# A change to a kernel

A Trainium2 kernel in raw Bass. Each change is traced through the code before it is run; then its result is given, and at the end why.

## The inputs

From the reference program:

~~~python
kernel_name = 'mk_conv_preact_d1_conv_nchw512_r2_c320a2'
_drawn_inputs = setup_inputs
def setup_inputs(seed: int=0):
    np.random.seed(seed)
    _w = jnp.asarray
    def _rec_inputs():
        import jax
        import jax.numpy as jnp
        _gk = jax.random.key(seed)
        x = -9.26e-05 + 0.9999 * jax.random.normal(jax.random.fold_in(_gk, 1), (32, 256, 48, 48), jnp.float32)
        return x
    x = _rec_inputs()
    def _L0_conv_setup():
        import jax, jax.numpy as jnp
        import numpy as np
        K = 3
        M = 4
        key = jax.random.key(seed)
        ks = jax.random.split(key, 10)
        N, C, H, W = (32, 256, 48, 48)
        Cm = C // M
        P = 256
        sc = 0.05
        x = jax.random.normal(ks[0], (N, C, H, W), jnp.float32)
        Wc = jax.random.normal(ks[1], (Cm, C), jnp.float32) * sc
        bc = jax.random.normal(ks[2], (Cm,), jnp.float32) * sc
        Wkk = jax.random.normal(ks[3], (K * K,), jnp.float32) * sc
        bkk = jax.random.normal(ks[4], (K * K,), jnp.float32) * sc
        Wck = jax.random.normal(ks[5], (Cm, 2), jnp.float32) * sc
        bck = jax.random.normal(ks[6], (Cm,), jnp.float32) * sc
        b_ad = jax.random.normal(ks[7], (Cm,), jnp.float32) * sc
        Wf = jax.random.normal(ks[8], (P, Cm), jnp.float32) * sc
        bf = jax.random.normal(ks[9], (P,), jnp.float32) * sc
        return {'x': x, 'Wc': Wc, 'bc': bc, 'Wkk': Wkk, 'bkk': bkk, 'Wck': Wck, 'bck': bck, 'b_ad': b_ad, 'Wf': Wf, 'bf': bf}
    _L0_conv_all = _L0_conv_setup()
    _L0_conv_in = {k: v for k, v in _L0_conv_all.items() if k in ('Wc', 'bc', 'Wkk', 'bkk', 'Wck', 'bck', 'b_ad', 'Wf', 'bf')}
    del _L0_conv_all
    return {'x': x, 'L0_conv_Wc': _L0_conv_in['Wc'], 'L0_conv_bc': _L0_conv_in['bc'], 'L0_conv_Wkk': _L0_conv_in['Wkk'], 'L0_conv_bkk': _L0_conv_in['bkk'], 'L0_conv_Wck': _L0_conv_in['Wck'], 'L0_conv_bck': _L0_conv_in['bck'], 'L0_conv_b_ad': _L0_conv_in['b_ad'], 'L0_conv_Wf': _L0_conv_in['Wf'], 'L0_conv_bf': _L0_conv_in['bf']}
def setup_inputs(seed=0):
    import zlib
    import numpy as np
    out = dict(_drawn_inputs(seed))
    spreads = {}
    factors = {'L0_conv_bc': 4.168,
     'L0_conv_Wkk': 64.0,
     'L0_conv_bkk': 8.0,
     'L0_conv_b_ad': 8.0,
     'L0_conv_bf': 4.329}
    for name, (base, spread) in spreads.items():
        noise = np.random.default_rng([zlib.crc32(name.encode()), seed]).standard_normal(out[name].shape)
        drawn = base * np.exp(spread * noise) if base else spread * noise
        out[name] = jnp.asarray(drawn.astype(out[name].dtype))
    for name, factor in factors.items():
        out[name] = (out[name] * factor).astype(out[name].dtype)
    return out
~~~

## The kernel

This version passes the check below. Parts that the changes do not touch are left out, as marked.

~~~python
from contextlib import ExitStack
import numpy as np
import concourse.bass as bass
import concourse.mybir as mybir
from concourse.alu_op_type import AluOpType as ALU
ACT = mybir.ActivationFunctionType
F32 = mybir.dt.float32
F16 = mybir.dt.float16
BF16 = mybir.dt.bfloat16
I32 = mybir.dt.int32
AX = mybir.AxisListType
P = 128
HALVES = 2
SIDE = 48
PIX = SIDE * SIDE
C = P * HALVES
CM = 64
K = 3
TAPS = K * K
TERMS = 3
BLOCK = SIDE // K
GROUP = 8
EPS = 1e-5
HROWS = SIDE // 2
HPIX = HROWS * SIDE
CHUNKS = 3
CROWS = HROWS // CHUNKS
CPIX = CROWS * SIDE
MAIN_ROWS = 10
MAIN = MAIN_ROWS * SIDE
REST_ROWS = HROWS - 2 * MAIN_ROWS
REST = REST_ROWS * SIDE
STACK_ROWS = 2 * (REST_ROWS + 1)
LEFT = 2
PITCH = LEFT + SIDE + 2
RING = 7
AHEAD = 5
MEAN, NEG = TAPS, TAPS + 1
FEATS = TAPS + 2
SQ = FEATS
STATS = FEATS + 1
ROOM = 16
HPAD = HPIX + ROOM
XN_BOUND = 136.0
F16_SAFE = 30000.0
EXPONENT_BITS = 0x7F800000
BANK = 512
CONV_BANKS = (0, 1)
F_BANK = 2
STATS_BANK = 7
KK_AT = 16
SHARED_AT = 32
SHARED = 4
OUT_UNITS = ((0, 0, 5), (0, 1, 2), (0, 2, 5), (1, 0, 2), (1, 2, 5), (1, 1, SHARED))
AIDED = (0, 3)
DIRECT = (1, 2, 4, 5)
LAST_UNITS = ((0, 2, 2), (1, 2, 5), (0, 0, 2), (0, 1, 5), (1, 0, 0), (1, 1, SHARED))
LAST_AIDED = 2
EARLY = 2
UNAIDED = 1
PIECES = ((0, MAIN, 0), (MAIN, MAIN, HPAD + REST), (2 * MAIN, REST, 2 * MAIN))
def count(images, add, per=1):
    return images * per + add
def wait(eng, sem, images, add=0, per=1):
    if count(images, add, per) > 0:
        eng.wait_ge(sem, count(images, add, per))
CONST_COLS = {
    "wc_t": HALVES * CM,
    "wf_t": HALVES * P,
    "bc": 1,
    "b_ad": 1,
    "bf": HALVES,
# ... lines 73 to 79 left out
def build(nc, x, consts, out):
    N = x.shape[0]
    assert N > RING
    ctx = ExitStack()
    with ctx:
        def sb(name, shape, dt=F32):
            return ctx.enter_context(nc.sbuf_tensor(name, shape, dt))
        def sem(name):
            return ctx.enter_context(nc.semaphore(name))
        const = sb("const", [P, sum(CONST_COLS.values())])
        first = dict(zip(CONST_COLS, np.cumsum([0, *CONST_COLS.values()]).tolist()))
        def part(name):
            return const[:, first[name]:first[name] + CONST_COLS[name]]
# ... lines 93 to 95 left out
        wft = part("wf_t").rearrange("p (t o) -> p t o", t=HALVES)
# ... lines 97 to 103 left out
        X = sb("X", [P, RING * HALVES * 2 * HPAD + 2 * BLOCK * SIDE])
# ... lines 105 to 122 left out
        Y = sb("Y", [P, 2, HPIX])
        ps = ctx.enter_context(nc.psum_tensor("ps", [P, 8, BANK], F32))
# ... lines 125 to 136 left out
        neg_ready = sem("neg_ready")
        squares = sem("squares")
        var_ready = sem("var_ready")
        feats_read = sem("feats_read")
        std_ready = sem("std_ready")
        norm_step = sem("norm_step")
        wcn_ready = sem("wcn_ready")
        relu_ready = sem("relu_ready")
        gains_ready = sem("gains_ready")
# ... lines 146 to 149 left out
        f_evac = sem("f_evac")
# ... lines 151 to 153 left out
        rest_mm = sem("rest_mm")
        y_main = sem("y_main")
        y_last = sem("y_last")
        y_rest = sem("y_rest")
# ... lines 158 to 160 left out
        added = sem("added")
        xd = x.rearrange("n (p t) f -> n p t f", t=HALVES)
        od = out.rearrange("n (p t) f -> n p t f", t=HALVES)
        DYN_STEPS, NORM_STEPS, UNITS = 4, 3, len(OUT_UNITS)
        def inside(i):
            return 0 <= i < N
        def half(u, t):
            return (u * HALVES + t) * 2 * HPAD
        def pixels(u, t):
            at = half(u, t)
            return X[:, at:at + 2 * HPAD].rearrange("p (s f) -> p s f", s=2)[:, :, 0:HPIX]
        def wait_loaded(eng, u, lap, t):
            eng.wait_ge(loaded[u][t], (lap + 1) * 16)
        def squares_known(n):
            return 2 * n + 2 if n <= EARLY else n + EARLY + 3
        def means_known(n):
            return 2 * n + 1 if n <= EARLY + 1 else squares_known(n - 1)
        def aided(n, k):
            return n >= UNAIDED and k in AIDED
        def results(n, k):
            if n < UNAIDED:
                return UNITS * n + k + 1
            before = UNITS * UNAIDED + len(DIRECT) * (n - UNAIDED)
            return before + (DIRECT.index(k) + 1 if n < N - 1 else k + 1 - (k > LAST_AIDED))
        def evacuations(n, k):
            return len(AIDED) * (n - UNAIDED) + (AIDED.index(k) + 1 if n < N - 1 else 1)
        def wait_left(eng, n, k):
            if aided(n, k):
                eng.wait_ge(evacuated, evacuations(n, k))
            else:
                eng.wait_ge(result, results(n, k))
        def wait_last_left(eng, k):
            if k == LAST_AIDED:
                eng.wait_ge(evacuated, evacuations(N - 1, k))
            else:
                eng.wait_ge(result, results(N - 1, k))
        def unit_out(u, t, piece):
            _, width, at = PIECES[piece]
            at += half(u, t)
            pitch = width if piece < 2 else width + ROOM
            return X[:, at:at + 2 * pitch].rearrange("p (b f) -> p b f", b=2)[:, :, 0:width]
        def unit_banks(bank):
            if bank == SHARED:
                return (SHARED, STATS_BANK), SHARED_AT
            return (bank, bank + 1), 0
        def unit_psum(piece, bank):
            (a, b), at = unit_banks(bank)
            return ps[:, a:b + 1:b - a, at:at + PIECES[piece][1]]
        def rest_bank(n):
            return 5 if n == 0 else 4 if n == N - 1 else 3
        def unit_lone(t):
            return lone[:, t, :].rearrange("p (b f) -> p b f", b=2)
        block = ctx.enter_context(nc.Block())
        @block.sync
        def _(sp):
            def load(n, t):
                u, lap = n % RING, n // RING
                wait(sp, stored[u][t], lap, per=16)
                sp.dma_start(pixels(u, t), xd[n, :, t, :].rearrange("p (s f) -> p s f", s=2)) \
                    .then_inc(loaded[u][t], 16)
            def store(n, t):
                sp.wait_ge(result, results(n, 2 if t == 0 else 5))
                if aided(n, 3 * t):
                    sp.wait_ge(added, evacuations(n, 3 * t))
                sp.dma_start(od[n, :, t, :].rearrange("p (s f) -> p s f", s=2), pixels(n % RING, t)) \
                    .then_inc(stored[n % RING][t], 16)
            def store_last(k):
                t, piece, _ = LAST_UNITS[k]
                _, width, _ = PIECES[piece]
                at = (0, PIX - 2 * MAIN, 2 * MAIN)[piece]
                if k == LAST_AIDED:
                    sp.wait_ge(added, evacuations(N - 1, k))
                else:
                    wait_last_left(sp, k)
                sp.dma_start(od[N - 1, :, t, at:at + 2 * width].rearrange("p (b f) -> p b f", b=2),
                             unit_out((N - 1) % RING, t, piece)).then_inc(stored[(N - 1) % RING][t], 16)
            def stack_rows(f, part, n):
                u, lap = n % RING, n // RING
                if inside(n):
                    if part == 0:
                        sp.wait_ge(f_evac, count(n, 1, 2))
                    else:
                        sp.wait_ge(flo_ready, count(n, 1))
                    lanes = slice(CM * part, CM * (part + 1))
                    some = REST_ROWS + 1
                    sp.dma_start(stack[lanes, n % 2, 0:some, :], f[0:CM, n % 2, HROWS + 1 - some:HROWS + 1, :]) \
                        .then_inc(stacked[u], 16)
                    sp.dma_start(stack[lanes, n % 2, some:STACK_ROWS, :], f[CM:P, n % 2, 1:1 + some, :]) \
                        .then_inc(stacked[u], 16)
            load(0, 0)
            load(0, 1)
            sp.dma_start(const[:], consts).then_inc(const_in, 16)
            for n in range(1, AHEAD):
                load(n, 0)
                load(n, 1)
            stack_rows(f_hi, 0, 0)
            stack_rows(f_lo, 1, 0)
            for i in range(N):
                stack_rows(f_hi, 0, i + 1)
                if i + AHEAD < N:
                    load(i + AHEAD, 0)
                    load(i + AHEAD, 1)
                stack_rows(f_lo, 1, i + 1)
                if i > 0:
                    store(i - 1, 0)
                    store(i - 1, 1)
            for k in (0, 1, 3, 2, 4, 5):
                store_last(k)
            for b in range(RING):
                for t in range(HALVES):
                    pieces = len(LAST_UNITS) // HALVES if b == (N - 1) % RING else 1
                    sp.wait_ge(stored[b][t], 16 * (len(range(b, N, RING)) + pieces - 1))
        @block.gpsimd
        def _(pool):
            nc.gpsimd.memset(spare[:], 0.0).then_inc(pads_zero, 1)
            nc.gpsimd.memset(feats[:], 0.0).then_inc(pads_zero, 1)
            nc.gpsimd.memset(f_hi[:], 0.0).then_inc(pads_zero, 1)
            nc.gpsimd.memset(f_lo[:], 0.0).then_inc(pads_zero, 1)
            pool.wait_ge(weights_ready, 1)
            def add_to_x(n, k, t, piece, bank):
                out = unit_out(n % RING, t, piece)
                pool.wait_ge(evacuated, evacuations(n, k))
                nc.gpsimd.tensor_tensor(out, out, unit_lone(t), ALU.add).then_inc(added, 1)
            def add_x(k, n):
                if inside(n) and n < N - 1 and aided(n, k):
                    add_to_x(n, k, *OUT_UNITS[k])
            def add_x_last():
                add_to_x(N - 1, LAST_AIDED, *LAST_UNITS[LAST_AIDED])
            def weight_sums(n):
                u, lap = n % RING, n // RING
                if not inside(n):
                    return
                pool.wait_ge(gains_ready, count(n, 1))
                wait(pool, dyn_lo_ready, n)
                w0 = ck[:, 0:1, :].to_broadcast([P, TAPS, CM])
                w1 = ck[:, 1:2, :].to_broadcast([P, TAPS, CM])
                b0 = ck[:, 2:3, :].to_broadcast([P, TAPS, CM])
                g = pool_g[:, n % 2, :].unsqueeze(2).to_broadcast([P, TAPS, CM])
                s = mean_act[:, n % 2, 0:TAPS].unsqueeze(2).to_broadcast([P, TAPS, CM])
                nc.gpsimd.tensor_tensor(dyn_a[:], w0, g, ALU.mult).then_inc(dyn_step, 1)
                nc.gpsimd.tensor_tensor(dyn_b[:], w1, s, ALU.mult).then_inc(dyn_step, 1)
                pool.wait_ge(dyn_step, count(n, 2, DYN_STEPS))
                nc.gpsimd.tensor_tensor(dyn_a[:], dyn_a[:], dyn_b[:], ALU.add).then_inc(dyn_step, 1)
                pool.wait_ge(dyn_step, count(n, 3, DYN_STEPS))
                nc.gpsimd.tensor_tensor(dyn_a[:], dyn_a[:], b0, ALU.add).then_inc(dyn_step, 1)
            def f_low(n):
                u, lap = n % RING, n // RING
                if inside(n):
                    pool.wait_ge(f_evac, count(n, 2, 2))
                    inner = (slice(None), n % 2, slice(1, 1 + HROWS), slice(LEFT, LEFT + SIDE))
                    nc.gpsimd.tensor_tensor(f_lo[inner], f32[:], f_hi[inner], ALU.subtract) \
                        .then_inc(flo_ready, 1)
            weight_sums(0)
            f_low(0)
            weight_sums(1)
            f_low(1)
            for i in range(1, N):
                add_x(0, i - 1)
                weight_sums(i + 1)
                f_low(i + 1)
                add_x(3, i - 1)
            add_x_last()
        @block.scalar
        def _(act):
            act.wait_ge(pads_zero, 1)
            nc.scalar.activation(spare[:, 1:2], spare[:, 0:1], ACT.Sqrt)
            def leave(n, k, t, piece, bank):
                wait(act, added, evacuations(n, k) - 2)
                act.wait_ge(out_mm, count(n, k + 1, UNITS))
                nc.scalar.activation(unit_lone(t), unit_psum(piece, bank), ACT.Identity,
                                     bias=out_bias[:, t:t + 1]).then_inc(evacuated, 1)
            def unit(k, n):
                if inside(n) and n < N - 1 and aided(n, k):
                    leave(n, k, *OUT_UNITS[k])
            def unit_last():
                leave(N - 1, LAST_AIDED, *LAST_UNITS[LAST_AIDED])
            def y_main_last():
                act.wait_ge(main_mm, N)
                nc.scalar.activation(Y[:, (N - 1) % 2, MAIN:2 * MAIN], ps[:, CONV_BANKS[1], 0:MAIN],
                                     ACT.Identity).then_inc(y_last, 1)
            def square_sum(t, n):
                u, lap = n % RING, n // RING
                if inside(n):
                    act.wait_ge(neg_ready, count(n, 1))
                    wait(act, squares, n, t - 1, HALVES)
                    nc.scalar.activation(unused[:, t], pixels(u, t), ACT.Square,
                                         scale=1.0 / SIDE, bias=neg_mean[:, n % 2, 1:2],
                                         accum_out=feats[:, (n + 1) % 2, t, SQ:SQ + 1]).then_inc(squares, 1)
            def channel_mean(t, n):
                u, lap = n % RING, n // RING
                if inside(n):
                    wait_loaded(act, u, lap, t)
                    wait(act, squares, n, t - 1, HALVES)
                    if n == 0:
                        act.wait_ge(pads_zero, 2)
                    wait(act, feats_read, n, -1)
                    nc.scalar.activation(unused[:, t], pixels(u, t), ACT.Identity, scale=1.0 / PIX,
                                         accum_out=feats[:, n % 2, t, MEAN:MEAN + 1]).then_inc(means, 1)
            def deviation(n):
                u, lap = n % RING, n // RING
                if inside(n):
                    act.wait_ge(var_ready, count(n, 1))
                    nc.scalar.activation(norm[:, n % 2, 1:2], norm[:, n % 2, 0:1], ACT.Sqrt) \
                        .then_inc(std_ready, 1)
            def f_out(n):
                u, lap = n % RING, n // RING
                if not inside(n):
                    return
                act.wait_ge(relu_ready, count(n, 1))
                wait(act, rest_mm, n, -1)
                if n == 0:
                    act.wait_ge(pads_zero, 4)
                act.wait_ge(f_mm, count(n, CHUNKS, CHUNKS))
                src = ps[:, F_BANK:F_BANK + CHUNKS, 0:CPIX].rearrange("p b (r w) -> p b r w", w=SIDE)
                bias = f_bias[:, n % 2:n % 2 + 1]
                rows = f_hi[:, n % 2, 1:1 + HROWS, LEFT:LEFT + SIDE]
                nc.scalar.activation(rows.rearrange("p (b r) w -> p b r w", b=CHUNKS), src, ACT.Relu,
                                     bias=bias).then_inc(f_evac, 1)
                wait(act, flo_ready, n)
                nc.scalar.activation(f32[:].rearrange("p (b r) w -> p b r w", b=CHUNKS), src, ACT.Relu,
                                     bias=bias).then_inc(f_evac, 1)
            def weights_high(n):
                u, lap = n % RING, n // RING
                if inside(n):
                    act.wait_ge(dyn_step, count(n, DYN_STEPS, DYN_STEPS))
                    wait(act, rest_mm, n, -1)
                    nc.scalar.activation(dyn_hi[:, n % 2], dyn_a[:], ACT.Relu).then_inc(dyn_hi_ready, 1)
            channel_mean(0, 0)
# ... lines 389 to 396 left out
            square_sum(0, 1)
            square_sum(1, 1)
            deviation(1)
            channel_mean(0, 2)
            channel_mean(1, 2)
            f_out(1)
            weights_high(1)
            for i in range(1, EARLY):
                square_sum(0, i + 1)
                square_sum(1, i + 1)
                unit(0, i - 1)
                deviation(i + 1)
                channel_mean(0, i + 2)
                channel_mean(1, i + 2)
                f_out(i + 1)
                unit(3, i - 1)
                weights_high(i + 1)
            square_sum(0, EARLY + 1)
            square_sum(1, EARLY + 1)
            channel_mean(0, EARLY + 2)
            channel_mean(1, EARLY + 2)
            for i in range(EARLY, N):
                unit(0, i - 1)
                deviation(i + 1)
                square_sum(0, i + 2)
                square_sum(1, i + 2)
                f_out(i + 1)
                unit(3, i - 1)
                weights_high(i + 1)
                channel_mean(0, i + 3)
                channel_mean(1, i + 3)
            y_main_last()
            unit_last()
        @block.vector
        def _(dve):
            done = [0]
            def link(ins):
                done[0] += 1
                ins.then_inc(setup_dve, 1)
                dve.wait_ge(setup_dve, done[0])
            def pow2_below(col):
                c = bnd[:, col:col + 1].bitcast(I32)
                link(nc.vector.tensor_scalar(c, c, EXPONENT_BITS, None, ALU.bitwise_and))
            def magnitudes():
                dve.wait_ge(const_in, 16)
                link(nc.vector.scalar_tensor_tensor(out=wc_abs[:], in0=wct[:], scalar=-1.0, in1=wct[:],
                                                    op0=ALU.mult, op1=ALU.max))
                link(nc.vector.scalar_tensor_tensor(out=bc_abs[:], in0=bcr[:], scalar=-1.0, in1=bcr[:],
                                                    op0=ALU.mult, op1=ALU.max))
                link(nc.vector.tensor_reduce(bnd[:, 6:8], kk[:], AX.X, ALU.max, apply_absolute_value=True))
                link(nc.vector.tensor_reduce(bnd[:, 8:11], ck[:], AX.X, ALU.max, apply_absolute_value=True))
            def f_bounds():
                dve.wait_ge(bound_mm, 1)
                link(nc.vector.scalar_tensor_tensor(out=f_bound[:], in0=ps[:, 0, 0:CM], scalar=XN_BOUND, in1=bc_abs[:],
                                                    op0=ALU.mult, op1=ALU.add))
                link(nc.vector.tensor_reduce(bnd[:, 2:3], f_bound[:], AX.X, ALU.max))
                link(nc.vector.tensor_scalar(bnd[:, 3:4], bnd[:, 2:3], 1e-20, 1.0 / F16_SAFE, ALU.max, ALU.mult))
                link(nc.vector.reciprocal(bnd[:, 4:5], bnd[:, 3:4]))
                pow2_below(4)
                link(nc.vector.reciprocal(bnd[:, 5:6], bnd[:, 4:5]))
                link(nc.vector.tensor_scalar(wct[:], wct[:], bnd[:, 4:5], None, ALU.mult))
                link(nc.vector.tensor_scalar(bcs[:], bcs[:], bnd[:, 4:5], None, ALU.mult))
            def weight_bounds():
                link(nc.vector.scalar_tensor_tensor(out=bnd[:, 11:12], in0=bnd[:, 2:3], scalar=bnd[:, 6:7],
                                                    in1=bnd[:, 7:8], op0=ALU.mult, op1=ALU.add))
                link(nc.vector.scalar_tensor_tensor(out=bnd[:, 11:12], in0=bnd[:, 11:12], scalar=bnd[:, 8:9],
                                                    in1=bnd[:, 10:11], op0=ALU.mult, op1=ALU.add))
                link(nc.vector.scalar_tensor_tensor(out=bnd[:, 11:12], in0=bnd[:, 2:3], scalar=bnd[:, 9:10],
                                                    in1=bnd[:, 11:12], op0=ALU.mult, op1=ALU.add))
                link(nc.vector.tensor_scalar(bnd[:, 11:12], bnd[:, 11:12], 1e-20, 1.0 / F16_SAFE, ALU.max, ALU.mult))
                link(nc.vector.reciprocal(bnd[:, 12:13], bnd[:, 11:12]))
                pow2_below(12)
                link(nc.vector.reciprocal(bnd[:, 13:14], bnd[:, 12:13]))
            def scaled_weights():
                dve.wait_ge(bias_mm, 1)
                link(nc.vector.tensor_tensor(out_bias[:], ps[:, 0, CM:CM + HALVES], bfs[:], ALU.add))
                link(nc.vector.tensor_scalar(wft[:], wft[:], bnd[:, 5:6], bnd[:, 13:14], ALU.mult, ALU.mult))
                link(nc.vector.tensor_scalar(kk[:, 0, :], kk[:, 0, :], bnd[:, 5:6], None, ALU.mult))
                link(nc.vector.tensor_scalar(ck[:], ck[:], bnd[:, 12:13], None, ALU.mult))
                link(nc.vector.tensor_scalar(ck[:, 1, :], ck[:, 1, :], bnd[:, 5:6], None, ALU.mult))
                nc.vector.tensor_copy(pst[:, KK_AT:KK_AT + TAPS], kk[:, 1, :]).then_inc(weights_ready, 1)
            def leave(n, k, t, piece, bank):
                dve.wait_ge(out_mm, count(n, k + 1, UNITS))
                out = unit_out(n % RING, t, piece)
                nc.vector.scalar_tensor_tensor(out=out, in0=unit_psum(piece, bank), scalar=out_bias[:, t:t + 1],
                                               in1=out, op0=ALU.add, op1=ALU.add).then_inc(result, 1)
            def unit(k, n):
                if inside(n) and n < N - 1 and not aided(n, k):
                    leave(n, k, *OUT_UNITS[k])
            def unit_last(k):
                leave(N - 1, k, *LAST_UNITS[k])
            def gains(n):
                u, lap = n % RING, n // RING
                if inside(n):
                    dve.wait_ge(f_mm, count(n, 1, CHUNKS))
                    wait(dve, f_evac, n, -2, 2)
                    wait(dve, dyn_step, n, 2 - 2 * DYN_STEPS, DYN_STEPS)
                    proj = ps[:, F_BANK + CHUNKS - 1, CPIX:CPIX + FEATS]
                    nc.vector.tensor_scalar(f_bias[:, n % 2:n % 2 + 1], proj[:, NEG:NEG + 1], bcs[:], None,
                                            ALU.add)
                    nc.vector.tensor_scalar(mean_act[:, n % 2], proj[:, 0:TAPS + 1], bcs[:], 0.0,
                                            ALU.add, ALU.max).then_inc(relu_ready, 1)
                    dve.wait_ge(relu_ready, count(n, 1))
                    nc.vector.scalar_tensor_tensor(out=pool_g[:, n % 2, :], in0=kk[:, 0, :],
                                                   scalar=mean_act[:, n % 2, MEAN:MEAN + 1],
                                                   in1=pst[:, KK_AT:KK_AT + TAPS], op0=ALU.mult, op1=ALU.add) \
                        .then_inc(gains_ready, 1)
            def begin_maxima(t, n):
                if n == 0:
                    dve.wait_ge(pads_zero, 2)
                wait_loaded(dve, n % RING, n // RING, t)
            def outer_maxima(t, n):
                u = n % RING
                if inside(n):
                    begin_maxima(t, n)
                    rows, at = BLOCK * SIDE, half(u, t)
                    pitch = HPAD + HPIX - rows
                    nc.vector.tensor_reduce(
                        feats[:, n % 2, t, 0:4 * K].rearrange("p (k l) -> p k l", k=2)[:, :, 0:K],
                        X[:, at:at + 2 * pitch].rearrange("p (k f) -> p k f", k=2)[:, :, 0:rows]
                        .rearrange("p k (h l w) -> p k l h w", h=BLOCK, l=K),
                        AX.XY, ALU.max).then_inc(maxima, 1)
            def middle_maxima(t, n):
                u = n % RING
                if inside(n):
                    begin_maxima(t, n)
                    rows, at = BLOCK // 2 * SIDE, half(u, t) + BLOCK * SIDE
                    pitch = HPAD - BLOCK * SIDE
                    nc.vector.tensor_reduce(
                        feats[:, n % 2, t, K:2 * K],
                        X[:, at:at + 2 * pitch].rearrange("p (k f) -> p k f", k=2)[:, :, 0:rows]
                        .rearrange("p k (h l w) -> p l k h w", h=BLOCK // 2, l=K),
                        AX.XYZ, ALU.max).then_inc(maxima, 1)
            def maximum(t, n):
                outer_maxima(t, n)
                middle_maxima(t, n)
            def y_main_out(n):
                u, lap = n % RING, n // RING
                if inside(n):
                    dve.wait_ge(main_mm, count(n, 1))
                    banks = 2 if n < N - 1 else 1
                    nc.vector.tensor_copy(Y[:, n % 2, 0:banks * MAIN].rearrange("p (b f) -> p b f", b=banks),
                                          ps[:, 0:banks, 0:MAIN]).then_inc(y_main, 1)
            def y_rest_out(n):
                u, lap = n % RING, n // RING
                if inside(n):
                    dve.wait_ge(rest_mm, count(n, 1))
                    nc.vector.tensor_copy(Y[:, n % 2, 2 * MAIN:HPIX], ps[:, rest_bank(n), 0:REST]) \
                        .then_inc(y_rest, 1)
            def variance(n):
                u, lap = n % RING, n // RING
                if inside(n):
                    dve.wait_ge(stats_mm, squares_known(n))
                    nc.vector.tensor_scalar(norm[:, n % 2, 0:1], pst[:, 1:2], pst[:, 3:4], EPS,
                                            ALU.add, ALU.add).then_inc(var_ready, 1)
            def normalise(n):
                u, lap = n % RING, n // RING
                if inside(n):
                    dve.wait_ge(std_ready, count(n, 1))
                    var, std, r0, e, half = (norm[:, n % 2, q:q + 1] for q in range(5))
                    nc.vector.reciprocal(r0, std).then_inc(norm_step, 1)
                    dve.wait_ge(norm_step, count(n, 1, NORM_STEPS))
                    nc.vector.scalar_tensor_tensor(out=e, in0=r0, scalar=var, in1=r0,
                                                   op0=ALU.mult, op1=ALU.mult).then_inc(norm_step, 1)
                    dve.wait_ge(norm_step, count(n, 2, NORM_STEPS))
                    nc.vector.tensor_scalar(half, e, -0.5, 1.5, ALU.mult, ALU.add).then_inc(norm_step, 1)
                    dve.wait_ge(norm_step, count(n, 3, NORM_STEPS))
                    wait(dve, f_mm, n, -CHUNKS, CHUNKS)
                    nc.vector.tensor_scalar(wcn_t[:, n % 2], wct[:], r0, half, ALU.mult, ALU.mult) \
                        .then_inc(wcn_ready, 1)
            def negate_mean(n):
                u, lap = n % RING, n // RING
                if inside(n):
                    dve.wait_ge(stats_mm, means_known(n))
                    wait(dve, squares, n, -HALVES, HALVES)
                    nc.vector.scalar_tensor_tensor(out=neg_mean[:, n % 2], in0=pst[:, 0:1].to_broadcast([P, 2]),
                                                   scalar=pst[:, 2:3], in1=neg_scale[:],
                                                   op0=ALU.add, op1=ALU.mult).then_inc(neg_ready, 1)
            def features(n):
                u, lap = n % RING, n // RING
                if inside(n):
                    dve.wait_ge(neg_ready, count(n, 1))
                    dve.wait_ge(maxima, count(n, 2 * HALVES, 2 * HALVES))
                    at = half(u, 0)
                    room = X[:, at:at + HALVES * 2 * HPAD].rearrange("p (t s f) -> p t s f", t=HALVES, s=2)
                    nc.vector.tensor_scalar(
                        room[:, :, :, HPIX:HPIX + FEATS],
                        feats[:, n % 2, :, 0:FEATS].unsqueeze(2).to_broadcast([P, HALVES, 2, FEATS]),
                        neg_mean[:, n % 2, 0:1], None, ALU.add).then_inc(feats_read, 1)
            def weights_low(n):
                u, lap = n % RING, n // RING
                if inside(n):
                    dve.wait_ge(dyn_hi_ready, count(n, 1))
                    nc.vector.scalar_tensor_tensor(out=dyn_lo[:, n % 2].rearrange("p k o -> p (k o)"),
                                                   in0=dyn_a[:].rearrange("p k o -> p (k o)"), scalar=0.0,
                                                   in1=dyn_hi[:, n % 2].rearrange("p k o -> p (k o)"),
                                                   op0=ALU.max, op1=ALU.subtract).then_inc(dyn_lo_ready, 1)
# ... lines 594 to 597 left out
            f_bounds()
            features(0)
            weight_bounds()
            variance(0)
            normalise(0)
            scaled_weights()
            gains(0)
            maximum(0, 1)
            negate_mean(1)
            maximum(1, 1)
            features(1)
            weights_low(0)
            maximum(0, 2)
            variance(1)
            normalise(1)
            y_main_out(0)
            gains(1)
            maximum(1, 2)
            negate_mean(2)
            features(2)
            y_rest_out(0)
            weights_low(1)
            for i in range(1, N - 1):
                middle_maxima(0, i + 2)
                middle_maxima(1, i + 2)
                variance(i + 1)
                if i >= EARLY:
                    negate_mean(i + 2)
                normalise(i + 1)
                unit(0, i - 1)
                unit(1, i - 1)
                gains(i + 1)
                outer_maxima(0, i + 2)
                if i < EARLY:
                    negate_mean(i + 2)
                outer_maxima(1, i + 2)
                features(i + 2)
                unit(2, i - 1)
                unit(3, i - 1)
                y_main_out(i)
                unit(4, i - 1)
                unit(5, i - 1)
                weights_low(i + 1)
                y_rest_out(i)
            unit(1, N - 2)
            y_rest_out(N - 1)
            unit(2, N - 2)
            unit(4, N - 2)
            unit(5, N - 2)
            unit_last(0)
            unit_last(1)
            y_main_out(N - 1)
            for k in (3, 4, 5):
                unit_last(k)
        @block.tensor
        def _(pe):
            def setup():
                pe.wait_ge(const_in, 16)
                for t in range(HALVES):
                    mm = nc.tensor.matmul(ps[:, 0, CM + t:CM + t + 1], wft[0:CM, t, :], bads[0:CM, :],
                                          start=True, stop=True)
                mm.then_inc(bias_mm, 1)
                group_means(0)
                pe.wait_ge(setup_dve, 1)
                for t in range(HALVES):
                    mm = nc.tensor.matmul(ps[:, 0, 0:CM], ones[:], wc_abs[:, t, :],
                                          start=(t == 0), stop=(t == HALVES - 1))
                mm.then_inc(bound_mm, 1)
            def conv_main(term, n):
                u, lap = n % RING, n // RING
                if not inside(n):
                    return
                if term == 0:
                    pe.wait_ge(f_evac, count(n, 1, 2))
                    pe.wait_ge(dyn_hi_ready, count(n, 1))
                    wait(pe, y_main, n)
                    if n == 0:
                        pe.wait_ge(weights_ready, 1)
                else:
                    pe.wait_ge(dyn_lo_ready if term == 1 else flo_ready, count(n, 1))
                w, f = ((dyn_hi, f_hi), (dyn_lo, f_hi), (dyn_hi, f_lo))[term]
                for tap in range(TAPS):
                    dy, dx = divmod(tap, K)
                    for q, h in ((0, 0), (1, 1), (0, 1), (1, 0)):
                        lanes = slice(CM * q, CM * (q + 1))
                        r = REST_ROWS * q + MAIN_ROWS * h + dy
                        mm = nc.tensor.matmul(
                            ps[CM * h:CM * (h + 1), CONV_BANKS[q], 0:MAIN],
                            w[lanes, n % 2, tap, :],
                            f[lanes, n % 2, r:r + MAIN_ROWS, LEFT - 1 + dx:LEFT - 1 + dx + SIDE],
                            start=(term == 0 and tap == 0), stop=(term == TERMS - 1 and tap == TAPS - 1))
                if term == TERMS - 1:
                    mm.then_inc(main_mm, 1)
            def conv_rest(n):
                u, lap = n % RING, n // RING
                if not inside(n):
                    return
                pe.wait_ge(dyn_lo_ready, count(n, 1))
                if n > 0:
                    pe.wait_ge(f_evac, count(min(n + 1, N - 1), 2, 2))
                if 0 < n < N - 1:
                    wait_left(pe, n - 1, 3)
                pe.wait_ge(stacked[u], (lap + 1) * 64)
                for w, lanes in ((dyn_hi, slice(0, P)), (dyn_lo, slice(0, CM))):
                    for tap in range(TAPS):
                        dy, dx = divmod(tap, K)
                        for h in range(2):
                            r = REST_ROWS * h + dy
                            mm = nc.tensor.matmul(
                                ps[CM * h:CM * (h + 1), rest_bank(n), 0:REST],
                                w[lanes, n % 2, tap, :],
                                stack[lanes, n % 2, r:r + REST_ROWS, LEFT - 1 + dx:LEFT - 1 + dx + SIDE],
                                start=(w is dyn_hi and tap == 0), stop=(w is dyn_lo and tap == TAPS - 1))
                mm.then_inc(rest_mm, 1)
            def project_f(n):
                u, lap = n % RING, n // RING
                if not inside(n):
                    return
                pe.wait_ge(wcn_ready, count(n, 1))
                pe.wait_ge(feats_read, count(n, 1))
                wait(pe, f_evac, n, 0, 2)
                wait(pe, relu_ready, n)
                if inside(n - 3):
                    wait_left(pe, n - 3, 5)
                for c in reversed(range(CHUNKS)):
                    width = CPIX + FEATS if c == CHUNKS - 1 else CPIX
                    if c == 1 and inside(n - 2):
                        wait_left(pe, n - 2, 1)
                    for t in range(HALVES):
                        for h in range(2):
                            at = half(u, t) + HPAD * h + CPIX * c
                            mm = nc.tensor.matmul(ps[CM * h:CM * (h + 1), F_BANK + c, 0:width],
                                                  wcn_t[:, n % 2, t, :], X[:, at:at + width],
                                                  start=(t == 0), stop=(t == HALVES - 1))
                    mm.then_inc(f_mm, 1)
            def product(n, k, t, piece, bank):
                at, width, _ = PIECES[piece]
                banks, col = unit_banks(bank)
                for q in range(2):
                    lanes = slice(CM * q, CM * (q + 1))
                    mm = nc.tensor.matmul(ps[:, banks[q], col:col + width], wft[lanes, t, :],
                                          Y[lanes, n % 2, at:at + width],
                                          start=True, stop=True)
                mm.then_inc(out_mm, 1)
            def unit(k, n):
                if not inside(n) or n == N - 1:
                    return
                f_left = count(min(n + 2, N - 1), 2, 2)
                if k == 0:
                    pe.wait_ge(y_main, count(n, 1))
                    if n == 0:
                        pe.wait_ge(y_rest, 1)
                    else:
                        wait_left(pe, n - 1, 5)
                if k == 1:
                    pe.wait_ge(y_rest, count(n, 1))
                    pe.wait_ge(f_evac, count(n + 1, 2, 2))
                    if n > 0:
                        wait_left(pe, n - 1, 3)
                if k == 2:
                    pe.wait_ge(y_rest, count(n, 1))
                    wait_left(pe, n, 0)
                if k == 3:
                    pe.wait_ge(f_evac, f_left)
                    wait_left(pe, n, 1)
                if k == 4:
                    wait_left(pe, n, 2)
                if k == 5:
                    pe.wait_ge(f_evac, f_left)
                    if n == N - 2:
                        pe.wait_ge(y_rest, N)
                    if n > 0:
                        wait_left(pe, n - 1, 5)
                product(n, k, *OUT_UNITS[k])
            def unit_last(k):
                if k == 0:
                    pe.wait_ge(y_rest, N)
                    wait_left(pe, N - 2, 3)
                if k == 1:
                    wait_left(pe, N - 2, 5)
                if k == 2:
                    pe.wait_ge(y_main, N)
                    wait_last_left(pe, 0)
                if k == 3:
                    pe.wait_ge(y_last, 1)
                    wait_last_left(pe, 1)
                if k == 5:
                    wait_left(pe, N - 2, 5)
                product(N - 1, k, *LAST_UNITS[k])
            def group_means(n):
                pe.wait_ge(means, count(n, HALVES, HALVES))
                wait(pe, gains_ready, n)
                wait(pe, neg_ready, n)
                wait(pe, var_ready, n)
                nc.tensor.matmul(pst[:, 0:3:2], gsum[:], feats[:, n % 2, :, MEAN],
                                 start=True, stop=True).then_inc(stats_mm, 1)
            def group_squares(n):
                pe.wait_ge(squares, count(n, HALVES, HALVES))
                wait(pe, var_ready, n)
                nc.tensor.matmul(pst[:, 1:4:2], gsum[:], feats[:, (n + 1) % 2, :, SQ],
                                 start=True, stop=True).then_inc(stats_mm, 1)
            def group_sums(n):
                if inside(n):
                    pe.wait_ge(squares, count(n, HALVES, HALVES))
                    pe.wait_ge(means, count(min(n + 1, N - 1), HALVES, HALVES))
                    pe.wait_ge(var_ready, count(n - 1, 1))
                    pe.wait_ge(neg_ready, count(n, 1))
                    nc.tensor.matmul(pst[:, 0:4], gsum[:], feats[:, (n + 1) % 2, :, MEAN:SQ + 1:SQ - MEAN],
                                     start=True, stop=True).then_inc(stats_mm, 1)
            setup()
# ... lines 808 to 849 left out
def kernel(x, L0_conv_Wc, L0_conv_bc, L0_conv_Wkk, L0_conv_bkk, L0_conv_Wck, L0_conv_bck,
# ... lines 851 to 855 left out
    def twice(a, axis):
        return np.concatenate([np.asarray(a)] * 2, axis)
    def every(a):
        return np.broadcast_to(np.asarray(a).reshape(1, -1), (P, np.size(a)))
# ... lines 860 to 878 left out
    args = [nc.dram_tensor(k, a.shape, mybir.dt.from_np(a.dtype), kind="ExternalInput").ap()
            for k, a in arrays.items()]
    out = nc.dram_tensor("out", (n, C, PIX), F32, kind="ExternalOutput").ap()
# ... lines 882 to 885 left out
~~~

## The check

Each version is built for the chip and then run in the instruction-level simulator with its race detector on. The run must end, and the outputs must be finite and agree with the reference within bounds. A version can fail by a data race, a semaphore race, a deadlock, NaN or inf, wrong values, a read of memory that it has not written, or a refusal by the build. The simulator fills memory that was never written with NaN and refuses most reads of bytes that still belong to an earlier tile. The race detector takes semaphore waits and drains, with what follows from them, as order. Queue order serves between TensorE's matmuls and transposes, except in the row-tile case below; on another engine it does not order a compute instruction's write after an earlier compute instruction's read, whatever the distance. It also counts as data races, when nothing orders them, two engines on one PSUM bank and 32-partition quadrant, reads included; two matmuls from different row tiles of one tiling mode into one bank and quadrant; and two Pool instructions in which different Q7 cores both read or both write the same 16 partitions, the cores being counted from each operand's start partition. A wait on an engine's compute instruction covers its earlier compute instructions. Most reads of SBUF or PSUM bytes last written under another tensor's name are refused, padding included.

## Change 1, to the kernel above

~~~diff
--- before.py
+++ after.py
@@ -47,14 +47,14 @@
 BANK = 512
 CONV_BANKS = (0, 1)
 F_BANK = 2
-STATS_BANK = 7
+STATS_BANK = 5
 KK_AT = 16
 SHARED_AT = 32
 SHARED = 4
-OUT_UNITS = ((0, 0, 5), (0, 1, 2), (0, 2, 5), (1, 0, 2), (1, 2, 5), (1, 1, SHARED))
-AIDED = (0, 3)
-DIRECT = (1, 2, 4, 5)
-LAST_UNITS = ((0, 2, 2), (1, 2, 5), (0, 0, 2), (0, 1, 5), (1, 0, 0), (1, 1, SHARED))
+OUT_UNITS = ((0, 0, 6), (0, 1, 2), (0, 2, 6), (1, 2, SHARED), (1, 0, 2), (1, 1, 6))
+AIDED = (0, 4)
+DIRECT = (1, 2, 3, 5)
+LAST_UNITS = ((0, 2, 2), (1, 2, SHARED), (0, 0, 2), (0, 1, 6), (1, 0, 0), (1, 1, SHARED))
 LAST_AIDED = 2
 EARLY = 2
 UNAIDED = 1
@@ -199,15 +199,13 @@
             at += half(u, t)
             pitch = width if piece < 2 else width + ROOM
             return X[:, at:at + 2 * pitch].rearrange("p (b f) -> p b f", b=2)[:, :, 0:width]
-        def unit_banks(bank):
-            if bank == SHARED:
-                return (SHARED, STATS_BANK), SHARED_AT
-            return (bank, bank + 1), 0
+        def unit_at(bank):
+            return SHARED_AT if bank == SHARED else 0
         def unit_psum(piece, bank):
-            (a, b), at = unit_banks(bank)
-            return ps[:, a:b + 1:b - a, at:at + PIECES[piece][1]]
+            at = unit_at(bank)
+            return ps[:, bank:bank + 2, at:at + PIECES[piece][1]]
         def rest_bank(n):
-            return 5 if n == 0 else 4 if n == N - 1 else 3
+            return 6 if n == 0 else 4
         def unit_lone(t):
             return lone[:, t, :].rearrange("p (b f) -> p b f", b=2)
         block = ctx.enter_context(nc.Block())
@@ -220,8 +218,8 @@
                     .then_inc(loaded[u][t], 16)
             def store(n, t):
                 sp.wait_ge(result, results(n, 2 if t == 0 else 5))
-                if aided(n, 3 * t):
-                    sp.wait_ge(added, evacuations(n, 3 * t))
+                if aided(n, AIDED[t]):
+                    sp.wait_ge(added, evacuations(n, AIDED[t]))
                 sp.dma_start(od[n, :, t, :].rearrange("p (s f) -> p s f", s=2), pixels(n % RING, t)) \
                     .then_inc(stored[n % RING][t], 16)
             def store_last(k):
@@ -315,10 +313,10 @@
             weight_sums(1)
             f_low(1)
             for i in range(1, N):
-                add_x(0, i - 1)
                 weight_sums(i + 1)
                 f_low(i + 1)
-                add_x(3, i - 1)
+                add_x(0, i - 1)
+                add_x(4, i - 1)
             add_x_last()
         @block.scalar
         def _(act):
@@ -409,7 +407,7 @@
                 channel_mean(0, i + 2)
                 channel_mean(1, i + 2)
                 f_out(i + 1)
-                unit(3, i - 1)
+                unit(4, i - 1)
                 weights_high(i + 1)
             square_sum(0, EARLY + 1)
             square_sum(1, EARLY + 1)
@@ -421,7 +419,7 @@
                 square_sum(0, i + 2)
                 square_sum(1, i + 2)
                 f_out(i + 1)
-                unit(3, i - 1)
+                unit(4, i - 1)
                 weights_high(i + 1)
                 channel_mean(0, i + 3)
                 channel_mean(1, i + 3)
@@ -556,8 +554,7 @@
                     var, std, r0, e, half = (norm[:, n % 2, q:q + 1] for q in range(5))
                     nc.vector.reciprocal(r0, std).then_inc(norm_step, 1)
                     dve.wait_ge(norm_step, count(n, 1, NORM_STEPS))
-                    nc.vector.scalar_tensor_tensor(out=e, in0=r0, scalar=var, in1=r0,
-                                                   op0=ALU.mult, op1=ALU.mult).then_inc(norm_step, 1)
+                    nc.vector.tensor_scalar(e, var, r0, r0, ALU.mult, ALU.mult).then_inc(norm_step, 1)
                     dve.wait_ge(norm_step, count(n, 2, NORM_STEPS))
                     nc.vector.tensor_scalar(half, e, -0.5, 1.5, ALU.mult, ALU.add).then_inc(norm_step, 1)
                     dve.wait_ge(norm_step, count(n, 3, NORM_STEPS))
@@ -614,12 +611,12 @@
             gains(1)
             maximum(1, 2)
             negate_mean(2)
-            features(2)
             y_rest_out(0)
             weights_low(1)
             for i in range(1, N - 1):
                 middle_maxima(0, i + 2)
                 middle_maxima(1, i + 2)
+                features(i + 1)
                 variance(i + 1)
                 if i >= EARLY:
                     negate_mean(i + 2)
@@ -631,7 +628,6 @@
                 if i < EARLY:
                     negate_mean(i + 2)
                 outer_maxima(1, i + 2)
-                features(i + 2)
                 unit(2, i - 1)
                 unit(3, i - 1)
                 y_main_out(i)
@@ -642,7 +638,7 @@
             unit(1, N - 2)
             y_rest_out(N - 1)
             unit(2, N - 2)
-            unit(4, N - 2)
+            unit(3, N - 2)
             unit(5, N - 2)
             unit_last(0)
             unit_last(1)
@@ -717,8 +713,7 @@
                 pe.wait_ge(feats_read, count(n, 1))
                 wait(pe, f_evac, n, 0, 2)
                 wait(pe, relu_ready, n)
-                if inside(n - 3):
-                    wait_left(pe, n - 3, 5)
+                wait(pe, y_rest, n, -1)
                 for c in reversed(range(CHUNKS)):
                     width = CPIX + FEATS if c == CHUNKS - 1 else CPIX
                     if c == 1 and inside(n - 2):
@@ -732,10 +727,10 @@
                     mm.then_inc(f_mm, 1)
             def product(n, k, t, piece, bank):
                 at, width, _ = PIECES[piece]
-                banks, col = unit_banks(bank)
+                col = unit_at(bank)
                 for q in range(2):
                     lanes = slice(CM * q, CM * (q + 1))
-                    mm = nc.tensor.matmul(ps[:, banks[q], col:col + width], wft[lanes, t, :],
+                    mm = nc.tensor.matmul(ps[:, bank + q, col:col + width], wft[lanes, t, :],
                                           Y[lanes, n % 2, at:at + width],
                                           start=True, stop=True)
                 mm.then_inc(out_mm, 1)
@@ -750,39 +745,37 @@
                     else:
                         wait_left(pe, n - 1, 5)
                 if k == 1:
-                    pe.wait_ge(y_rest, count(n, 1))
                     pe.wait_ge(f_evac, count(n + 1, 2, 2))
                     if n > 0:
-                        wait_left(pe, n - 1, 3)
+                        wait_left(pe, n - 1, 4)
                 if k == 2:
                     pe.wait_ge(y_rest, count(n, 1))
                     wait_left(pe, n, 0)
                 if k == 3:
                     pe.wait_ge(f_evac, f_left)
+                    pe.wait_ge(var_ready, count(min(n + 2, N - 1), 1))
+                    pe.wait_ge(neg_ready, count(min(n + 3, N - 1), 1))
+                    pe.wait_ge(gains_ready, count(min(n + 2, N - 1), 1))
+                if k == 4:
+                    pe.wait_ge(f_evac, f_left)
                     wait_left(pe, n, 1)
-                if k == 4:
+                if k == 5:
                     wait_left(pe, n, 2)
-                if k == 5:
-                    pe.wait_ge(f_evac, f_left)
-                    if n == N - 2:
-                        pe.wait_ge(y_rest, N)
-                    if n > 0:
-                        wait_left(pe, n - 1, 5)
                 product(n, k, *OUT_UNITS[k])
             def unit_last(k):
                 if k == 0:
                     pe.wait_ge(y_rest, N)
+                    wait_left(pe, N - 2, 4)
+                if k == 1:
                     wait_left(pe, N - 2, 3)
-                if k == 1:
-                    wait_left(pe, N - 2, 5)
                 if k == 2:
                     pe.wait_ge(y_main, N)
                     wait_last_left(pe, 0)
                 if k == 3:
                     pe.wait_ge(y_last, 1)
+                    wait_left(pe, N - 2, 5)
+                if k == 5:
                     wait_last_left(pe, 1)
-                if k == 5:
-                    wait_left(pe, N - 2, 5)
                 product(N - 1, k, *LAST_UNITS[k])
             def group_means(n):
                 pe.wait_ge(means, count(n, HALVES, HALVES))
~~~

### Trace

1. The hunks, in order.
 - Constants: `STATS_BANK` goes 7 to 5. `OUT_UNITS` becomes k0 banks 6/7, k1 2/3, k2 6/7 (rest piece), k3 SHARED 4/5 (rest piece, t=1), k4 2/3, k5 6/7. AIDED is (0, 4). `LAST_UNITS` k1 moves to SHARED and k3 to 6.
 - `unit_at` replaces `unit_banks`; a unit always takes `bank` and `bank + 1`. `rest_bank` is 6 for image 0 and 4 otherwise (before: 5, then 3, and 4 for the last).
 - SP `store` takes `AIDED[t]`. Pool `add_x` moves after `f_low`. ACT `unit(3)` becomes `unit(4)`.
 - DVE: `e` is computed by `tensor_scalar`; `features` moves to the start of the next iteration; the tail runs `unit(3, N - 2)` in place of `unit(4)`.
 - PE: `project_f` waits on `y_rest` instead of a unit's exit. The waits of `unit` and `unit_last` are rewritten, and `y_rest` at N in `unit` is dropped.

2. Layout. Banks 0,1 conv; 2,3,4 f; 5 stats with kk at 16..24; 6,7 units. SHARED columns start at 32, and the rest piece is 4*48 = 192 wide, so it takes columns 32..223. In `LAST_UNITS` k5 the width is 480, ending at 512. Stats columns 0..3 and kk columns lie below 32. Nothing else puts data over kk, since `rest_bank(0)` left bank 5. A `first_mm` clears bits and not data (the Trainium skill, PSUM page), so kk survives the stats matmuls.

3. `tensor_scalar(e, var, r0, r0, mult, mult)`: (var*r0)*r0 against (r0*var)*r0, the same value. Both pointer scalars are fp32 [P,1], and r0 is covered by `norm_step` at `count(n, 1, 3)`. Legal and ordered.

4. Does the moved `features(i + 1)` read or leave a hazard? At i=1, `features(2)` follows `middle_maxima(.., 3)`. It waits `maxima` at 12, and the two newer increments are 13 and 14, from the same in-order engine. It reads `feats[0]` while the middles write `feats[1]`. The old reader of `feats[1]`, `features(1)`, is covered by `gains(1)`: its wait on `f_mm` follows `project_f(1)`, which waits `feats_read`. In a middle trip i=10, `middle_maxima(.., 12)` overwrites `feats[0]`, read by `features(10)` in trip 9, and `gains(10)` in trip 9 waits `f_mm`. `negate_mean(12)` over `neg_mean[0]` closes on the same wait. The last, i=N-2=30, does `features(31)`. ACT `channel_mean(4)` needs `feats_read` 3, which is `features(2)` in trip 1. No cycle here.

5. Pool order. `leave` for k0 of image n waits `added` at `evacuations(n,0)-2`, which is image n-1's k0. Pool does that in its iteration n, before image n's additions, and `weight_sums`/`f_low` ahead of it need only f work. DVE `results` uses DIRECT (1,2,3,5), four per image, and the DVE order 1,2,3,5 agrees. `store(n,1)` waits `results(n,5)` and the k4 addition.

6. Bank 5, steady state. PE `unit(3, n)` waits `var_ready` n+2, `neg_ready` n+3 and `gains_ready` n+2. These are the DVE reads of pst in iteration n+1, all issued before `unit(2)` and `unit(3)` there. After it, `group_sums(n+3)` must follow DVE's exit of unit 3. `unit(0, n+1)` waits `wait_left(n, 5)`, a later DVE result, and `conv_rest(n+1)` waits `wait_left(n, 3)`. The PE schedule itself is left out. For n=0, `neg_ready` 4 needs `group_means(3)` before `unit(3, 0)`, and that place is not printed.

7. Bank 4, steady state. Users: `project_f(m)` chunk 2, `unit(3, n)`, `conv_rest(n)`. `project_f(m)` waits f_out(m-1), `relu_ready` m and `y_rest` m-1, which is `y_rest_out(m-2)`; that DVE op also follows `unit(3, m-3)`. `unit(3, n)` waits `f_evac` for n+2 and `gains_ready`, and `unit(2, n)` before it waits `y_rest` n+1. `conv_rest(n+1)` waits unit 3's exit. For images 1 to N-2 the bank is handed over with a wait each time.

8. Bank 4 at the last image. With N=32, `conv_rest(31)` now meets `unit(3, 30)` in bank 4, `rest_bank(31)` being 4. In `conv_rest`, `if 0 < n < N - 1: wait_left(pe, n - 1, 3)` is skipped for n=31. Before the change bank 4 was guarded on the other side: `unit(5, 30)`, then the SHARED unit, had `if n == N - 2: pe.wait_ge(y_rest, N)`. The SHARED unit is now k3, and that wait is gone.

9. Is DVE's read of the last rest ordered against `unit(3, 30)`? The DVE tail is `unit(1, 30)`, `y_rest_out(31)`, `unit(2, 30)`, `unit(3, 30)`. `y_rest_out(31)` reads `ps[:, 4, 0:192]`; PE `unit(3, 30)` writes bank 4 columns 32..223, all partitions. First case: PE issues `conv_rest(31)` before `unit(3, 30)`. The waits of unit 3 are `f_evac` 64, `var_ready` 32, `neg_ready` 32, `gains_ready` 32. All the DVE parts of these belong to iteration i=30, before the tail.

10. Does an earlier PE wait reach `y_rest_out(31)`? `unit(2, 30)` waits `y_rest` 31 (image 30) and `wait_left(30, 0)`, an ACT exit. `unit(1, 30)` waits `f_evac` and `wait_left(29, 4)`, ACT too. `unit(0, 30)` waits `y_main` 31 and `wait_left(29, 5)`, from loop trip 30. A `conv_main(31)` would wait `y_main` 31 and `dyn_lo_ready` 32, both loop trip 30. The first printed waits past the point are `wait_left(n, 2)` in k=5 and `y_rest` N in `unit_last(0)`, both after unit 3, because `out_mm` counts fix the unit order. `wait_left(30, 1)` in k=4 is later than unit 3 and names a DVE op ahead of `y_rest_out(31)`. So nothing printed orders the PE write after the DVE read: two engines on bank 4, all four quadrants, and overlapping columns.

11. Second case: PE issues `conv_rest(31)` after `unit(3, 30)`. DVE reads unit 3's result only after `y_rest_out(31)`, which waits `rest_mm` 32, so `conv_rest(31)` would overwrite bank 4 before that exit: wrong values. Waiting for the exit first would be a cycle. The DVE tail, with `y_rest_out(31)` between units 1 and 2, and the skipped `wait_left(.., 3)` both point to the first case. The PE tail that settles the order is left out.

12. The rest, briefly. Bank 6: k2 waits k0's exit, k5 waits k2's, the next k0 waits k5's, image 0 waits `y_rest` 1. Last units: k0 in bank 2 waits `wait_left(30, 4)`, k1 in SHARED waits unit 3's exit, k3 waits unit 5's, and k5 waits last unit 1's. These hold.

13. Weighing. Both PE orders break bank 4 at the last image: the likelier one is an unordered PE write against the DVE read in `y_rest_out(N - 1)`, the other gives wrong values. The race detector reports the former whatever the timing. A deadlock at `unit(3, 0)` through `group_means(3)` is only possible, in unseen lines. The forecast is a data race on PSUM bank 4 between `unit(3, N - 2)` and `y_rest_out(N - 1)`.

Verdict before the run: it fails with a data race (chance of passing: 14 in 100).

### Result

The version failed with a data race.

~~~text
PsumBankConflict: PSUM bank conflict (core 0): PE WRITE(ps) and the earlier DVE READ(ps) both use PSUM bank 4, partitions 0-31, and nothing orders them: the earlier instruction is DVE instruction #689 and engine PE is only synchronized with DVE instructions through #688.
Prior Instruction I-3499 : DVE TensorCopy wait:S[rest_mm]>=31 out=[dt.float32@Y_set+960:[[2304, 128], [1, 192]]] in=[dt.float32@ps_set+2048:[[4096, 128], [1, 192]]]  update:S[y_rest]++1
Current Instruction I-9810 :  PE Matmult wait:S[stacked_3]>=320 out=[dt.float32@ps_set+2048:[[4096, 64], [1, 192]]] in=[dt.float16@stack_set+521:[[1040, 128], [52, 4], [1, 48]], dt.float16@dyn_hi_set+576:[[1152, 128], [1, 64]]] start_tensor_calc=True stop_tensor_calc=False tile_size=(128, 64) tile_position=(0, 0) 
~~~

## Trying a fix

The trace forecast another pair on bank 4. The PE write is tap 0 of `conv_rest(31)`: `stacked_3` at 320 is lap 4. The read, #689, is `y_rest_out(30)`: `rest_mm` at 31. `dyn_lo_ready` at 32 covers only `weights_low(31)`, #688, just ahead. The new `rest_bank` puts images 30 and 31 in bank 4; formerly banks 3 and 4. Middle images are covered by `wait_left(pe, n - 1, 3)`, skipped here. `conv_rest(31)` precedes `unit(2, 30)`, whose `y_rest` 31 would cover #689, so waiting for unit 3's exit would deadlock. A repair must supply `y_rest` 31 in `conv_rest`. The same slip lets `unit(3, 30)` overwrite bank 4 unordered with `y_rest_out(31)`; it needs the dropped `y_rest` 32 wait.

~~~diff
--- before.py
+++ after.py
@@ -694,4 +694,6 @@
                 if 0 < n < N - 1:
                     wait_left(pe, n - 1, 3)
+                if n == N - 1:
+                    pe.wait_ge(y_rest, n)
                 pe.wait_ge(stacked[u], (lap + 1) * 64)
                 for w, lanes in ((dyn_hi, slice(0, P)), (dyn_lo, slice(0, CM))):
@@ -757,4 +759,6 @@
                     pe.wait_ge(neg_ready, count(min(n + 3, N - 1), 1))
                     pe.wait_ge(gains_ready, count(min(n + 2, N - 1), 1))
+                    if n == N - 2:
+                        pe.wait_ge(y_rest, N)
                 if k == 4:
                     pe.wait_ge(f_evac, f_left)
~~~

`y_rest` 31 orders `conv_rest(31)` after #689; the DVE reaches that copy right after `weights_low(31)`, already awaited, and it needs only `conv_rest(30)`. `y_rest` 32 orders `unit(3, 30)` after `y_rest_out(31)`, which needs `conv_rest(31)`, earlier on PE, and `unit(1, 30)` ahead of it on DVE. So neither wait closes a cycle. Middle images ran clean; the risk left is a hidden fault in the last units, whose printed waits agree. Chance of passing: 82 in 100.

The patched version passed the check.

The run ends with no race reported. The patch cures the reported fault: `conv_rest(31)` now waits for the copy out of the bank that it overwrites. The patched version was not run on a chip. The second wait, before `unit(3, 30)`, was not tested alone, and part of the PE schedule is left out, so its need is not proven. "The same slip" is wrong for that pair: image 31's rest lay in bank 4 before the change too, and what opens the pair is the SHARED unit's move to k3, ahead of `wait_left(n, 2)`, without its `y_rest` wait. "A repair must supply `y_rest` 31 in `conv_rest`" is too strict: the same wait on PE between `conv_rest(30)` and `conv_rest(31)` would also order the two. "covers only `weights_low(31)`" is too narrow: that wait covers every earlier DVE instruction too.

## Why change 1 failed

The checker's rule decides: two engines on one PSUM bank and quadrant need an order, reads included. Before the change, the last two rest copies lay in different banks, and the `y_rest` wait of `unit(1, 30)`, now dropped, came ahead of `conv_rest(31)` on PE: either kept this write and read apart.

The Trainium skill's PSUM page says that a TensorE write overlapping a VectorE read there raises `PSUM_COLLISION` and mostly corrupts the read, so the values on a chip can be wrong.

The trace in hindsight. The trace reached the outcome by a neighbouring pair. Step 8 came nearest: it saw bank 4 for image 31 and the skipped wait, but never asked about `y_rest_out(30)`.

Step 13, "between `unit(3, N - 2)` and `y_rest_out(N - 1)`", is false: the reported pair is `conv_rest(31)` and `y_rest_out(30)`.

Step 9, "All the DVE parts of these belong to iteration i=30", is false: `neg_ready` 32 comes from `negate_mean(31)` in trip 29.

Step 7, "For images 1 to N-2 the bank is handed over with a wait each time", is false at image 30: its rest copy hands bank 4 to `conv_rest(31)` with no wait.

Step 5, "need only f work", is false, though the outcome does not turn on it: `weight_sums` also waits `dyn_lo_ready`, which comes from `weights_low` on the DVE.

Steps 6, 10 and 11 rested on the left-out PE schedule. The first run settles step 11: `unit(2, 30)` waits `y_rest` 31, so `conv_rest(31)` precedes it, and the first case holds. The run got past `unit(3, 0)`, so there is no deadlock there.

The trace's own pair likely races too, which no run tested; the patched version has a wait against it.

To carry over. When a change puts into one PSUM bank what lay in separate banks, list each access of that bank against the other engines' accesses to it, the first and last images included. Check waits skipped by a boundary condition, and which instruction of the other engine the remaining waits reach.
